# A change to a kernel

A Trainium2 kernel in raw Bass. Each change is traced through the code before it is run; then its result is given, and at the end why.

## The inputs

The reference program's inputs, by name, type and shape:

~~~text
x: float32 [64, 32, 256]
cond_2048: float32 [64, 256]
L0_cond_ada_w: float32 [256, 1536]
L0_cond_ada_b: float32 [1536]
L0_cond_qkv_w: float32 [256, 6144]
L0_cond_qkv_b: float32 [6144]
L0_cond_out_w: float32 [2048, 256]
L0_cond_out_b: float32 [256]
L0_cond_ffn_w1: float32 [256, 1024]
L0_cond_ffn_b1: float32 [1024]
L0_cond_ffn_w2: float32 [1024, 256]
L0_cond_ffn_b2: float32 [256]
L1_cond_W_ih: float32 [256, 768]
L1_cond_W_hh: float32 [256, 768]
L1_cond_b_ih: float32 [768]
L1_cond_b_hh: float32 [768]
L2_cond_rms_weight: float32 [256]
L2_cond_Wk: float32 [256, 256]
L2_cond_Wo: float32 [256, 256]
L2_cond_ln_gamma: float32 [256]
L2_cond_ln_beta: float32 [256]
L3_cond_coupling: float32 [256, 256]
L3_cond_bias: float32 [256]
~~~

## The kernel

This version passes the check below. Parts that the changes do not touch are left out, as marked.

~~~python
import numpy as np
import concourse.bass as bass
from concourse import mybir
F32 = mybir.dt.float32
F32R = mybir.dt.float32r
BF16 = mybir.dt.bfloat16
ACT = mybir.ActivationFunctionType
ALU = mybir.AluOpType
AX = mybir.AxisListType
P = 128
B, T, D = 64, 32, 256
KC = D // P
TOK = B * T
NG = 4
GT = TOK // NG
# ... lines 16 to 18 left out
HEADS, DH = 16, 128
NU = 4
HU = HEADS // NU
# ... lines 22 to 24 left out
NBLK, BLK = 8, T // 8
DT, EPSILON, ALPHA, BETA, CLAMP = 0.01, 0.08, 0.7, 0.8, 20.0
# ... lines 27 to 29 left out
A_ = EPSILON * C_
# ... lines 31 to 34 left out
K5 = 1 - (A_ * BETA / 3) * (1 + 2 * K2 + 2 * K3 + K4)
# ... lines 36 to 51 left out
SOFT = ("max", "sub", "sum", "recip", "norm", "tr0", "tr1", "tr2", "tr3")
# ... lines 53 to 62 left out
RK_ACT = ("V5", "th1a", "th1b", "sq1", "V4", "th2a", "th2b", "sq2", "th3a", "th3b", "sq3", "Da", "Db", "th4a", "th4b",
          "sq4", "V3")
RK_DVE = ("q", "U2", "Z2", "w1", "q2a", "q2b",
          "t3", "s1", "Z3", "w2", "q3a", "q3b",
          "s2", "Z4", "s3", "w3", "q4a", "q4b",
          "s4", "P", "w4", "E1", "qa", "qb")
RK_POOL = ("store", "U4", "m", "b4", "U3")
POOL_DVE = ("score_vec", "wo_sum", "wqr", "wo_mean", "wo_c", "copy7", "scaled06", "resid06", "score06", "max06", "scaled7", "resid7", "score7",
# ... lines 71 to 82 stand in the diff
    return 1 + at(step, RK_POOL, name) - (1 if step >= 0 else 0)
def build(nc, xT, cond, ada_w, qkv_w, out_w, ffn_w1, ffn_w2, w_ih, w_hh, wk, wo, coup, vecs, out):
    from contextlib import ExitStack
    ctx = ExitStack()
    base = (nc.sbuf_base + 127) // 128 * 128
# ... lines 88 to 99 left out
    with ctx:
        x_all, ada, vec, cnd, ones, eps_t, gb, idle, perm = row(
            base, ("x_all", [P, KC, TOK], F32), ("ada", [P, 12, B], F32), ("vec", [P, NVEC], F32),
            ("cnd", [P, KC, B], F32), ("ones", [P, P], F32),
# ... lines 104 to 114 left out
        sq0, xc0, sq1, xc1, x_end = row(x_off, ("sq0", [P, KC, GT], F32), ("xc0", [P, KC, GT], F32),
# ... lines 116 to 129 left out
        (xtb, xtb_end) = row(a_w, ("xtb", [P, KC, T + 1, B], F32))
        (xorig, fc, fsq, frs, gel, ysc, ih_raw, hh, ih_hi, ih_lo, wk_sb, wo_sb, cp, blk, blk_part, f_end) = row(
            xtb_end, ("xorig", [P, KC, TOK], F32), ("fc", [P, KC, GT], F32),
            ("fsq", [P, KC, GT], F32), ("frs", [P, GT], F32), ("gel", [P, 2, GT], F32), ("ysc", [P, KC, GT], F32),
            ("ih_raw", [P, KC, 3 * D], F32), ("hh", [P, KC, 3 * D], F32),
            ("ih_hi", [P, KC, 3 * D], F32R), ("ih_lo", [P, KC, 3 * D], F32R),
            ("wk_sb", [P, KC, D], F32), ("wo_sb", [P, KC, D], F32), ("cp", [P, KC, D], F32),
# ... lines 137 to 142 left out
        (frs4, s_r2, s_sc, s_out1, s_at, s_wb, s_wb1, l_end) = row(
            perm + 32 * KB, ("frs4", [P, T, B], F32), ("s_r2", [P, NBLK * B], F32), ("s_sc", [P, NBLK, B], F32), ("s_out1", [P, NBLK, B], F32), ("s_at", [P, NBLK, B], F32),
            ("s_wb", [P, NBLK, B], F32), ("s_wb1", [P, NBLK, B], F32))
        assert l_end <= perm + 80 * KB and y_end == perm + 80 * KB
        yt, yt2, _ = row(perm, ("yt", [P, KC, T, B], F32), ("yt2", [P, KC, T, B], F32))
        (wqr, wo_c, wo_m, s_mx, s_rs, att, awo_sb, blk_old, s_end) = row(
            perm + 80 * KB, ("wqr", [P, KC, P], F32), ("wo_c", [P, KC, D], F32), ("wo_m", [P, KC], F32), ("s_mx", [P, 2, B], F32),
            ("s_rs", [P, NBLK * B], F32), ("att", [P, KC, B], F32), ("awo_sb", [P, KC, B], F32), ("blk_old", [P, KC, B], F32))
        keys, keys2, k_end = row(xtb_end + 24 * KB, ("keys", [P, KC, NBLK * B], F32), ("keys2", [P, KC, NBLK * B], F32))
        assert g_end <= a_w and s_end <= perm + 88 * KB and k_end <= xtb_end + 32 * KB
        RKN = ("q", "qraw", "q2", "q3", "q4", "w", "w4", "Z2", "Z3", "Z4", "E1", "U3", "U4", "V3", "V4", "m", "b4", "P", "D0", "D1", "D2", "th0", "th1")
        rk = {}
        off = xtb_end
        for n in RKN:
            rk[n], off = place("rk_" + n, [P, KC, B], F32, off)
        cpc, ident, db, off = row(off, ("cpc", [P, KC, D], F32), ("ident", [P, P], F32), ("db", [P, 8], F32))
        assert off <= xtb_end + 24 * KB
        ps = ctx.enter_context(nc.psum_tensor("ps", [P, 8, 512], F32))
        PJ = (0, 1)
        SB = 2
        OB = (3, 4)
        YB = (5, 6)
        TB = 7
        UP = (PJ[0], PJ[1], SB)
        ACC = (OB, YB, OB, PJ)
        def up_bank(k):
            return UP[k % 3] if k < MC * (NG - 1) else (*YB, SB)[k % 3]
        RK_PSUM = (("t3", 0, 0), ("U2", 0, 1), ("s1", 0, 2), ("s2", 0, 3),
                   ("s3", 0, 2), ("s4", 0, 3), ("qsq", 1, 0), ("V5", 6, 0))
        for n, bank, slot in RK_PSUM:
            rk[n] = ps[:, bank, KC * B * slot:KC * B * (slot + 1)].rearrange("p (c b) -> p c b", b=B)
# ... lines 174 to 180 stand in the diff
        ld_w = [sem(f"ld_w{i}") for i in range(2)]
        ld_ffn = [sem(f"ld_ffn{i}") for i in range(2)]
        ld_stage, ld_late, ld_early = sem("ld_stage"), sem("ld_late"), sem("ld_early")
        hi0, mod0, ld_ada2 = sem("hi0"), sem("mod0"), sem("ld_ada2")
        consts, ada_mm, ada_dn, w_hi0, w_rdy, pool_w, wo_rdy = (sem(n) for n in (
# ... lines 186 to 194 left out
            "l2_pe", "l2_dve", "l2_act", "l2_pool", "m_hi_s", "m_lo_s", "fw_1", "fw_2"))
        l2_mod, acc_done, ld_xo, xo_done, new_rows, y_old_hi, y_old, gb_done = (sem(n) for n in (
            "l2_mod", "acc_done", "ld_xo", "xo_done", "new_rows", "y_old_hi", "y_old", "gb_done"))
        up_done, gel_done, glo_done, down_done, fgate, ffn_out = (sem(n) for n in (
            "up_done", "gel_done", "glo_done", "down_done", "fgate", "ffn_out"))
# ... lines 200 to 208 stand in the diff
        def col(name, i):
            return vec[:, VEC[name] + i:VEC[name] + i + 1]
        def ada_rows(which, g, c=None):
            lo = 2 * which
            bs = bass.ds(g * GB, GB) if not isinstance(g, int) else slice(g * GB, g * GB + GB)
            if c is not None:
                return ada[:, lo + c, bs].unsqueeze(2).to_broadcast([P, GB, T])
            return ada[:, lo:lo + 2, bs].unsqueeze(3).to_broadcast([P, KC, GB, T])
# ... lines 217 to 225 left out
        def gate2(g, c, n):
            return ada[:, 2 * GATE2 + c, g * GB:g * GB + GB].unsqueeze(2).to_broadcast([P, GB, n])
        def batch_part(tile, c, lo, hi):
            return tile[:, c, 0:GT].rearrange("p (t b) -> p t b", b=B)[:, :, lo:hi]
        def quarter(tile, j, c=None):
            rows = tile[:, :, 8 * j:8 * j + 8, :]
            return rows.rearrange("p c t b -> p c (t b)") if c is None else rows[:, c].rearrange("p t b -> p (t b)")
        def by_row(tile, j):
            return tile[:, 8 * j:8 * j + 8, :].rearrange("p t b -> p (t b)").unsqueeze(1).to_broadcast([P, KC, GT])
# ... lines 235 to 241 left out
        def _(sp):
# ... lines 243 to 280 left out
            for i in range(4):
                sp.wait_ge(rk_pool, rk_pool_count(8 * (i + 1), "store") if i < 3 else len(RK_POOL) * T)
                sp.dma_start(out[:, :, 8 * i:8 * i + 8, :], xtb[:, :, 8 * i:8 * i + 8, :]).then_inc(stored, 16)
            sp.wait_ge(stored, 64)
        @block.tensor
        def _(pe):
# ... lines 287 to 299 left out
            def stat_of_sum(src, s):
                pe.matmul(ps[:, TB, :], ones[:, :], src, start=True, stop=True).then_inc(s, 1)
# ... lines 302 to 492 left out
            def input_gates(j, lo, hi):
                for i in range(lo, hi):
# ... lines 495 to 508 left out
                    r = pe.matmul(ps[:, PJ[n % 2], :], (ih_hi if term != 1 else ih_lo)[:, c, ms],
                                  (y_hi if term != 2 else y_lo)[:, c, js], start=i % 6 == 0, stop=i % 6 == 5)
                    if i % 6 == 5:
                        r.then_inc(gi_mm, 1)
            def state_tile(t, part, c, k, bank, twice=True):
                ms = slice((KC * part + c) * P, (KC * part + c) * P + P)
                h_ = ht[:, t % 2, k, :]
                if twice:
# ... lines 517 to 528 stand in the diff
                for k in range(KC):
                    r = pe.matmul(ps[:, PJ[c], 0:OLD * B], wk_sb[:, k, c * P:c * P + P],
                                  blk[:, k, 0:OLD, :].rearrange("p n b -> p (n b)"), start=k == 0, stop=k == KC - 1)
                r.then_inc(p_keys, 1)
            def score_old(k):
                pe.wait_ge(p_act, at(0, POOL_ACT, f"square{k}"))
                r = pe.matmul(ps[:, PJ[0], 0:OLD * B], wqr[:, k, :], keys[:, k, 0:OLD * B], start=k == 0, stop=k == KC - 1)
                if k == KC - 1:
                    r.then_inc(p_pe, 1)
            def rms_old():
                for k in range(KC):
                    r = pe.matmul(ps[:, PJ[1], 0:OLD * B], ones[:, :], keys2[:, k, 0:OLD * B], start=k == 0, stop=k == KC - 1)
                r.then_inc(p_pe, 1)
            def pool_ahead(t):
# ... lines 543 to 550 stand in the diff
                if t in (28, 29):
                    keys_old(t - 28)
                if t == 30:
                    score_old(0)
                if t == 31:
# ... lines 556 to 586 left out
            def keys7_mm():
                pe.wait_ge(blk7, 1)
                for c in range(KC):
                    for k in range(KC):
                        r = pe.matmul(ps[:, SB, c * B:c * B + B], wk_sb[:, k, c * P:c * P + P], blk[:, k, OLD, :],
                                      start=k == 0, stop=k == KC - 1)
                r.then_inc(p_keys, 1)
            def score7():
                pe.wait_ge(p_dve, at(0, POOL_DVE, "copy7"))
                for k in range(KC):
                    r = pe.matmul(ps[:, OB[1], 0:B], wqr[:, k, :], keys[:, k, OLD * B:], start=k == 0, stop=k == KC - 1)
                r.then_inc(p_pe, 1)
            def rms7():
                pe.wait_ge(p_act, at(0, POOL_ACT, "square7"))
# ... lines 601 to 631 stand in the diff
                return ap.unsqueeze(1).to_broadcast([P, 2, B])
            def coupled(k, c, kk, first, last):
                th, w = rk[f"th{k % 2}"][:, kk, :], cpc[:, kk, c * P:c * P + P]
                if last:
                    return pe.matmul(ps[:, RK_BANK[k % 2][c], 0:B], w, th, start=first, stop=last)
                return pe.matmul(ps[:, RK_BANK[k % 2][c], 0:2 * B], w, twice(th), start=first, stop=last)
            def linear(k, z):
                for c in range(KC):
# ... lines 640 to 646 stand in the diff
                tanh_done(t, k, "b")
                coupled(k, 0, 1, False, True).then_inc(rk_pe, 1)
                coupled(k, 1, 0, False, False)
                coupled(k, 1, 1, False, True).then_inc(rk_pe, 1)
            def chunks_together(t, k):
                tanh_done(t, k, "a")
                coupled(k, 0, 0, False, False)
                coupled(k, 1, 0, False, False)
# ... lines 655 to 667 stand in the diff
            for t in range(T):
                if t:
                    pe.wait_ge(rk_dve, RK_START + at(t - 1, RK_DVE, "E1"))
                    linear(1, "E1")
                    chunks_together(t, 1)
# ... lines 673 to 686 left out
        def _(act):
# ... lines 688 to 690 left out
            def ln_sqrt(g):
# ... lines 692 to 696 left out
                act.activation(rs[:, :], ps[:, TB, :], ACT.Sqrt, bias=eps_t[:, 0:1]).then_inc(ln_act, 1)
            def high(g):
                act.wait_ge(ln_pool, 3 * g)
                act.activation(x_hi[g % 2][:, :, :], xc[g % 2][:, :, :], ACT.Copy).then_inc(x1_hi, 1)
            def query(n, u, h):
# ... lines 702 to 706 left out
                act.activation(qk[:, 0, h % 2, :], ps[:, PJ[0], :], ACT.Identity,
                               bias=col("qkv_b", HU * u + h)).then_inc(act_evac, 1)
            def value(n, i):
# ... lines 710 to 712 left out
                act.activation(V[:, i, :], ps[:, PJ[0], :], ACT.Copy).then_inc(act_evac, 1)
            def exp(U):
                act.wait_ge(soft, len(SOFT) * U + 2)
                act.activation(Pr[:, :, :], Pr[:, :, :], ACT.Exp, scale=DH ** -0.5).then_inc(exp_done, 1)
            def out_high(U, u, h):
                act.wait_ge(pv_done, 1 + 4 * U + h + 1)
                act.wait_ge(out_done, 1 + 4 * U + max(h - 1, 0))
                act.activation(o_hi[:, h % 2, :], ps[:, OB[h % 2], :], ACT.Identity,
                               bias=col("qkv_b", 2 * HEADS + HU * u + h)).then_inc(ohi_done, 1)
            def first_high(kc, src):
                act.wait_ge(ld_w[kc], 16)
                act.activation(W_hi[:, 0, kc, :, :].rearrange("p a b -> p (a b)"), src[:, :, :].rearrange("p a b -> p (a b)"),
                               ACT.Copy).then_inc(w_hi0, 1)
# ... lines 726 to 731 left out
            for c in range(KC):
                act.wait_ge(mod0, 4 + c)
                act.activation(x_hi[0][:, c, :], xc[0][:, c, :], ACT.Copy).then_inc(hi0, 1)
# ... lines 735 to 743 left out
            def l2_sqrt(g):
# ... lines 745 to 747 left out
                act.activation((frs if g else rs)[:, :], ps[:, TB, :], ACT.Sqrt, bias=eps_t[:, 0:1]).then_inc(l2_act, 1)
            def m_high(g):
# ... lines 750 to 755 left out
                for c in range(KC):
                    act.wait_ge(*((l2_mod, at(g - 1, LN2_MOD, f"shift{c}")) if g else (l2_pool, 3)))
                    act.activation(m_hi[g % 2][:, c, :], (fc if g else xc[0])[:, c, :], ACT.Copy).then_inc(m_hi_s, 1)
            def hidden(k):
# ... lines 760 to 763 left out
                act.activation(gel[:, k % 2, :], ps[:, up_bank(k), :], ACT.Gelu, bias=col("ffn_b1", m)).then_inc(gel_done, 1)
                if g:
                    act.wait_ge(*((down_done, (MC - 1) * (g - 1) + m + 1) if m < MC - 1 else (acc_done, KC * g)))
                act.activation(g_hi[:, m, :], ps[:, up_bank(k), :], ACT.Gelu, bias=col("ffn_b1", m)).then_inc(gel_done, 1)
# ... lines 768 to 814 left out
            for k in range(4, MC * NG):
# ... lines 816 to 823 left out
                if m == 6 and g == NG - 2:
                    act.wait_ge(ld_late, 80)
                    act.activation(ih_hi[:, :, :], ih_raw[:, :, :], ACT.Copy).then_inc(iw_hi, 1)
# ... lines 827 to 831 left out
            def gates_out(j, n):
                m = n if j else FIRST_GATES[n]
                act.wait_ge(gi_mm, 6 * j + n + 1)
                act.activation(gi[:, m, 8 * j:8 * j + 8, :].rearrange("p t b -> p (t b)"), ps[:, PJ[n % 2], :],
                               ACT.Identity, bias=gb[:, m:m + 1]).then_inc(gi_act, 1)
            def recur(t):
# ... lines 838 to 844 left out
                def keep_out(c):
                    act.activation(zcg[:, c, :], az[:, c, :], ACT.Sigmoid, scale=-1.0).then_inc(gru_act, 1)
# ... lines 847 to 872 left out
                if t in (29, 30):
                    c = t - 29
                    act.wait_ge(p_keys, c + 1)
                    act.activation(keys[:, c, 0:OLD * B], ps[:, PJ[c], 0:OLD * B], ACT.Copy).then_inc(p_act, 1)
                    act.activation(keys2[:, c, 0:OLD * B], ps[:, PJ[c], 0:OLD * B], ACT.Square).then_inc(p_act, 1)
            def first_tanh():
                act.wait_ge(rk_dve, RK_START - 1)
                for c in range(KC):
                    act.activation(rk["th1"][:, c, :], rk["qraw"][:, c, :], ACT.Tanh).then_inc(rk_th0, 1)
            def first_scaled():
                for name, factor in (("V3", K3), ("V4", K4)):
                    act.activation(rk[name][:, :, :], rk["P"][:, :, :], ACT.Copy, scale=factor).then_inc(rk_first, 1)
                act.activation(rk["w4"][:, :, :], rk["qraw"][:, :, :], ACT.Square, scale=(C_ / 3) ** 0.5).then_inc(rk_first, 1)
# ... lines 886 to 892 left out
            def act_event(name):
                return at(0, POOL_ACT, name)
            def inverse_rms(cols, bank, matmul, ln):
                act.wait_ge(p_pe, at(0, POOL_PE, matmul))
                act.activation(s_rs[:, cols], ps[:, bank, 0:cols.stop - cols.start], ACT.Ln, bias=eps_t[:, 0:1]).then_inc(p_act, 1)
                act.wait_ge(p_act, act_event(ln))
                act.activation(s_rs[:, cols], s_rs[:, cols], ACT.Exp, scale=-0.5).then_inc(p_act, 1)
                act.wait_ge(p_act, act_event(ln) + 1)
                act.activation(s_r2[:, cols], s_rs[:, cols], ACT.Square).then_inc(p_act, 1)
            act.preload_act_table_set(LOG_EXP)
            inverse_rms(slice(0, OLD * B), PJ[1], "rms06", "ln06")
# ... lines 904 to 948 stand in the diff
                def tanhs(k, src, step, names):
                    for c in range(KC):
                        if step >= 0:
                            dve_done(names[c], step)
                        act.activation(rk[f"th{k % 2}"][:, c, :], rk[src][:, c, :], ACT.Tanh).then_inc(rk_act, 1)
                def square(src, factor):
                    act.activation(rk["qsq"][:, :, :], rk[src][:, :, :], ACT.Square, scale=factor ** 0.5).then_inc(rk_act, 1)
                if t:
                    dve_done("P", t - 1)
                    scaled("V5", K5)
                    tanhs(1, "qraw", t - 1, ("qa", "qb"))
                    dve_done("q")
                    square("q", C_ / 3)
# ... lines 962 to 968 stand in the diff
                drive(t + 2)
                tanhs(4, "q4", t, ("q4a", "q4b"))
                square("q4", C_ / 9)
                dve_done("P")
                scaled("V3", K3)
        @block.vector
        def _(dve):
            start_counts(dve, "dve")
            dve.memset(idle[:, :], 0.0)
            dve.memset(ones[:, :], 1.0 / D)
            dve.memset(eps_t[:, :], LN_EPS).then_inc(consts, 1)
            def ln_center(g):
# ... lines 981 to 985 left out
                dve.tensor_tensor(xc[g % 2][:, :, :], group(x_all, g),
                                  ps[:, TB, :].unsqueeze(1).to_broadcast([P, KC, GT]), ALU.subtract).then_inc(ln_dve, 1)
            def ln_recip(g):
                dve.wait_ge(ln_act, 2 * g + 2)
                dve.reciprocal(rs[:, :], rs[:, :]).then_inc(ln_dve, 1)
# ... lines 991 to 993 left out
            def key(n, u, h):
# ... lines 995 to 997 left out
                dve.tensor_scalar(qk[:, 1, h % 2, :], ps[:, PJ[1], :], col("qkv_b", HEADS + HU * u + h), None,
                                  ALU.add).then_inc(dve_evac, 1)
            def value(n, i):
# ... lines 1001 to 1003 left out
                dve.tensor_copy(V[:, i, :], ps[:, PJ[1], :]).then_inc(dve_evac, 1)
            def out_low(U, u, h):
                dve.wait_ge(ohi_done, 4 * U + h + 1)
                dve.scalar_tensor_tensor(o_lo[:, h % 2, :], ps[:, OB[h % 2], :], col("qkv_b", 2 * HEADS + HU * u + h),
                                         o_hi[:, h % 2, :].bitcast(F32), ALU.add, ALU.subtract).then_inc(olo_done, 1)
# ... lines 1009 to 1012 left out
            def soft_a(U):
# ... lines 1014 to 1018 left out
                dve.tensor_tensor(Pr[:, :, :], S, mx[:, :].unsqueeze(2).to_broadcast(whole), ALU.subtract).then_inc(soft, 1)
            def soft_b(U):
# ... lines 1021 to 1023 left out
                dve.reciprocal(sm[:, :], sm[:, :]).then_inc(soft, 1)
                soft_wait(U, "recip")
                dve.tensor_tensor(Pr[:, :, :], Pr[:, :, :], sm[:, :].unsqueeze(2).to_broadcast(whole), ALU.mult).then_inc(soft, 1)
# ... lines 1027 to 1032 left out
            def l2_center(g):
# ... lines 1034 to 1038 left out
                dve.tensor_tensor((fc if g else xc[0])[:, :, :], group(x_all, g),
                                  ps[:, TB, :].unsqueeze(1).to_broadcast([P, KC, GT]), ALU.subtract).then_inc(l2_dve, 1)
            def l2_recip(g):
                dve.wait_ge(l2_act, 2 * g + 2)
                f = frs if g else rs
                dve.reciprocal(f[:, :], f[:, :]).then_inc(l2_dve, 1)
# ... lines 1045 to 1048 left out
            def l2_modulate(g, which, op, needs):
                for c in range(KC):
                    dve.wait_ge(l2_mod, at(g - 1, LN2_MOD, needs[c]))
                    rows = by_batch(fc[:, c, :])
                    dve.tensor_tensor(rows, rows, ada_rows(which, g, c), op).then_inc(l2_mod, 1)
# ... lines 1054 to 1066 left out
            def gate(g):
# ... lines 1068 to 1070 left out
                for c in range(KC):
                    if c:
                        dve.wait_ge(gate_done, 1 + at(g, GATE, "add0"))
                    dve.scalar_tensor_tensor(by_batch(scratch), by_batch(ps[:, YB[c], :]), col("out_b", c),
                                             ada_rows(GATE1, g, c), ALU.add, ALU.mult).then_inc(gate_done, 1)
                    dve.wait_ge(gate_done, 1 + at(g, GATE, f"gate{c}"))
                    dve.tensor_tensor(group(x_all, g, c), group(x_all, g, c), scratch, ALU.add).then_inc(gate_done, 1)
# ... lines 1078 to 1173 left out
            def ffn_gate(g):
                for c in range(KC):
# ... lines 1176 to 1178 left out
                    dve.scalar_tensor_tensor(by_batch(ysc[:, c, :]), by_batch(ps[:, ACC[g][c], :]), col("ffn_b2", c),
                                             gate2(g, c, T), ALU.add, ALU.mult).then_inc(fgate, 1)
            for k in range(4, MC * NG):
# ... lines 1182 to 1200 left out
                if m == 7 and g == NG - 2:
# ... lines 1202 to 1204 left out
                    dve.tensor_tensor(gb[:, 0:4], vec[:, VEC["b_ih"]:VEC["b_ih"] + 4], vec[:, VEC["b_hh"]:VEC["b_hh"] + 4],
                                      ALU.add).then_inc(gb_done, 1)
            dve.wait_ge(up_done, MC * NG)
            dve.tensor_copy(ht[:, 0, :, :], cnd[:, :, :]).then_inc(h0, 1)
            def tail_gate(c, rows, n):
                dve.scalar_tensor_tensor(rows(ysc[:, c, :]), rows(ps[:, ACC[NG - 1][c], :]), col("ffn_b2", c),
                                         gate2(NG - 1, c, n), ALU.add, ALU.mult).then_inc(fgate, 1)
# ... lines 1212 to 1216 left out
            for c in range(KC):
                dve.wait_ge(fgate, KC * (NG - 1) + c + 1)
                dve.tensor_tensor(xtb[:, c, 0:8, B - GB:B].rearrange("p t b -> p b t"), first_rows(ysc[:, c, :]),
                                  first_rows(group(xorig, NG - 1, c)), ALU.add).then_inc(new_rows, 1)
# ... lines 1221 to 1227 left out
            def step(name, r):
                r.then_inc(p_dve, 1)
            def done(name):
                dve.wait_ge(p_dve, at(0, POOL_DVE, name))
# ... lines 1232 to 1238 left out
            step("wo_c", dve.tensor_tensor(wo_c[:, :, :], wo_sb[:, :, :], wo_m[:, :].unsqueeze(2).to_broadcast([P, KC, D]),
                                           ALU.subtract))
            def prepare_rk(t):
                if t == 1:
                    dve.wait_ge(ffn_out, KC * NG)
                    dve.tensor_scalar(db[:, 0:KC], vec[:, VEC["l3_bias"]:VEC["l3_bias"] + KC], C_, -C_ * SHIFT, ALU.mult,
                                      ALU.add).then_inc(db_done, 1)
# ... lines 1246 to 1249 left out
                if t == 4:
                    dve.tensor_scalar(rk["P"][:, :, :], cnd[:, :, :], C_, -C_ * SHIFT, ALU.mult, ALU.add).then_inc(rk_dve, 1)
            def center(j, c):
                dve.wait_ge(p_mean, j + 1)
                dve.tensor_tensor(quarter(yt, j, c), quarter(xtb, j, c), ps[:, MEAN_BANK[j], :], ALU.subtract).then_inc(p_cen, 1)
            dve.wait_ge(h0, 1)
            def recur(t):
# ... lines 1257 to 1265 left out
                def pre_r(c):
                    pe_(f"r{c}")
                    dve.tensor_tensor(ar[:, c, :], ps[:, R_BANK[c], 0:B], gate(0, c), ALU.add).then_inc(gru_dve, 1)
                def pre_z(c):
                    pe_(f"z{c}")
                    dve.tensor_tensor(az[:, c, :], ps[:, Z_BANK[c], 0:B], gate(1, c), ALU.add).then_inc(gru_dve, 1)
                def r_hn(c):
                    pe_(f"hn{c}")
                    act_(f"r{c}")
                    dve.scalar_tensor_tensor(rn[:, c, :], ps[:, N_BANK[c], 0:B], col("b_hh", 4 + c), rg[:, c, :],
                                             ALU.add, ALU.mult).then_inc(gru_dve, 1)
                def pre_n(c):
                    mine(f"r_hn{c}")
                    dve.tensor_tensor(pn[:, c, :], rn[:, c, :], gate(2, c), ALU.add).then_inc(gru_dve, 1)
# ... lines 1280 to 1285 left out
                def state(c):
                    if t > 1:
                        dve.wait_ge(gru_out, t - 1)
                    mine(f"zc_n{c}")
                    dve.tensor_tensor(new[:, c, :], zn[:, c, :], zh[:, c, :], ALU.add).then_inc(gru_dve, 1)
# ... lines 1291 to 1317 left out
            dve.wait_ge(blk_done, 3 * NBLK)
            dve.wait_ge(gru_dve, len(GRU_DVE) * T)
            dve.tensor_tensor(blk[:, :, OLD, :], blk_old[:, :, :], ht[:, T % 2, :, :], ALU.add).then_inc(blk7, 1)
# ... lines 1321 to 1323 left out
            def act_done_(name):
                dve.wait_ge(p_act, at(0, POOL_ACT, name))
            resid = s_wb[:, :, :].rearrange("p n b -> p (n b)")
            def scored(part, cols, score_ps, rms_ps):
                act_done_(f"inv{part}")
                dve.wait_ge(p_pe, at(0, POOL_PE, f"score{part}"))
                step(f"scaled{part}", dve.tensor_tensor(scores_[:, cols], score_ps, s_rs[:, cols], ALU.mult))
                act_done_(f"sq{part}")
                step(f"resid{part}", dve.scalar_tensor_tensor(resid[:, cols], rms_ps, LN_EPS, s_r2[:, cols], ALU.add, ALU.mult))
                done(f"resid{part}")
                step(f"score{part}", dve.scalar_tensor_tensor(scores_[:, cols], resid[:, cols], 3.0, scores_[:, cols],
                                                              ALU.subtract, ALU.mult))
            dve.wait_ge(p_keys, KC + 1)
            step("copy7", dve.tensor_copy(keys[:, :, OLD * B:], ps[:, SB, 0:KC * B].rearrange("p (c b) -> p c b", b=B)))
            scored("06", old, ps[:, PJ[0], 0:OLD * B], ps[:, PJ[1], 0:OLD * B])
            done("score06")
            step("max06", dve.reduce_max(s_mx[:, 1, :], s_sc[:, 0:OLD, :].rearrange("p n b -> p b n"), axis=AX.X))
            scored("7", new, ps[:, OB[1], 0:B], ps[:, OB[0], 0:B])
            done("score7")
            step("score_max", dve.tensor_tensor(s_mx[:, 1, :], s_mx[:, 1, :], s_sc[:, OLD, :], ALU.max))
            done("score_max")
            step("score_sub", dve.tensor_tensor(s_at[:, :, :], s_sc[:, :, :], s_mx[:, 1, :].unsqueeze(1).to_broadcast(spread),
                                                ALU.subtract))
            act_done_("exp")
            dve.wait_ge(p_pe, at(0, POOL_PE, "blocks0"))
            step("mul0", dve.tensor_tensor(s_wb[:, :, :], ps[:, BLK_OUT[0], :].rearrange("p (n b) -> p n b", b=B), s_at[:, :, :],
                                           ALU.mult))
            done("mul0")
            step("att0", dve.reduce_sum(att[:, 0, :], s_wb[:, :, :].rearrange("p n b -> p b n"), axis=AX.X))
# ... lines 1353 to 1359 stand in the diff
            step("awo", dve.tensor_tensor(awo, att[:, :, :], sum_inverse, ALU.mult))
            dve.tensor_tensor(awo_sb[:, :, :], att[:, :, :], sum_inverse, ALU.mult).then_inc(p_awo, 1)
            done("awo")
            def add_att(j):
                dve.wait_ge(p_cen, 2 * j + 2)
                for c in range(KC):
                    rows = yt[:, c, 8 * j:8 * j + 8, :]
                    r = dve.tensor_tensor(rows, rows, awo[:, c, :].unsqueeze(1).to_broadcast([P, 8, B]), ALU.add)
                r.then_inc(p_y, 1)
# ... lines 1369 to 1374 stand in the diff
            dve.wait_ge(p_dev, 2)
            for c in range(KC):
                r = dve.scalar_tensor_tensor(quarter(yt, 0, c), quarter(yt, 0, c), col("ln_gamma", c), ps[:, VAR_BANK[0], :],
                                             ALU.mult, ALU.mult)
            r.then_inc(p_norm, 1)
            dve.wait_ge(p_norm, 1)
            dve.wait_ge(p_beta, 1)
            dve.tensor_tensor(quarter(xtb, 0), quarter(xtb, 0), quarter(yt, 0), ALU.add).then_inc(rk0, 1)
            r_ = {n: rk[n][:, :, :] for n in rk}
            STT = dve.scalar_tensor_tensor
            M, Ad, Su = ALU.mult, ALU.add, ALU.subtract
            dve.wait_ge(rk_dve, RK_START - 1)
            dve.wait_ge(rk_act, 2)
            dve.tensor_tensor(r_["E1"], r_["D0"], r_["P"], Su).then_inc(rk_dve, 1)
            for t in range(T):
                def mine(name, step=t):
                    dve.wait_ge(rk_dve, RK_START + at(step, RK_DVE, name))
                def pool(name, step=t):
                    dve.wait_ge(rk_pool, rk_pool_count(step, name))
                def act_done(name):
                    dve.wait_ge(rk_act, RK_ACT_START + at(t, RK_ACT, name))
# ... lines 1396 to 1398 left out
                def half(name, c):
                    return rk[name][:, c, :]
                def inc(r):
                    r.then_inc(rk_dve, 1)
                if t:
                    mine("qb", t - 1)
                    inc(dve.tensor_scalar(r_["q"], r_["qraw"], CLAMP, -CLAMP, ALU.min, ALU.max))
# ... lines 1406 to 1412 stand in the diff
                if t:
                    act_done("sq1")
                else:
                    dve.wait_ge(rk_first, 1 + RK_FIRST.index("sq1"))
                inc(STT(r_["w"], r_["qsq" if t else "w4"], -(C_ + 1), r_["q"], Ad, M))
# ... lines 1418 to 1423 left out
                if t == 0:
                    dve.wait_ge(rk_first, 1 + RK_FIRST.index("V5"))
                inc(STT(r_["s1"], r_["q"], W1, r_["V5"], M, Ad))
# ... lines 1427 to 1449 left out
                inc(dve.tensor_scalar(r_["P"], r_["s4"], C_ * (CLAMP - SHIFT), C_ * (-CLAMP - SHIFT), ALU.min, ALU.max))
# ... lines 1451 to 1461 left out
        def _(pool):
            TT, TS = pool.tensor_tensor, pool.tensor_scalar
            def modulate(buf, factors, which_scale, which_shift, g, s_dve, s_pool, before=0):
                pool.wait_ge(s_dve, 2 * (g + before) + 2)
                TT(buf[:, :, :], buf[:, :, :], factors[:, :].unsqueeze(1).to_broadcast([P, KC, GT]), ALU.mult).then_inc(s_pool, 1)
# ... lines 1467 to 1477 left out
            def split(hi, lo, src):
                nonlocal n
                pool.wait_ge(*((ld_stage, 16 * n) if n else (ld_early, 16)))
                TS(hi, src, 1.0, 0.0, ALU.mult, ALU.add).then_inc(pool_w, 1)
                pool.wait_ge(pool_w, 2 * n + 1)
                TT(lo, src, hi.bitcast(F32), ALU.subtract).then_inc(pool_w, 1)
# ... lines 1484 to 1492 left out
            def sum_inputs(g, to):
                TT(to[:, 0, :], group(x_all, g, 0), group(x_all, g, 1), ALU.add).then_inc(x_sum, 1)
            def sum_squares(of, squares, count):
                pool.wait_ge(squares, count)
                TT(of[:, 0, :], of[:, 0, :], of[:, 1, :], ALU.add).then_inc(sq_sum, 1)
# ... lines 1498 to 1513 left out
            def ffn_high(hi, src, ld, unit, s_w):
                pool.wait_ge(ld, 16)
                pool.wait_ge(proj_done, 12 * (NU * (NG - 1) + unit))
                TS(hi[:, :, :], src[:, :, :], 1.0, 0.0, ALU.mult, ALU.add).then_inc(s_w, 1)
            def ffn_low(lo, hi, src, unit, s_w):
                pool.wait_ge(proj_done, 12 * (NU * (NG - 1) + unit))
                pool.wait_ge(s_w, 1)
                TT(lo[:, :, :], src[:, :, :], hi[:, :, :].bitcast(F32), ALU.subtract).then_inc(s_w, 1)
            def with_input(g):
# ... lines 1523 to 1525 left out
                TT(group(xorig, g), group(xorig, g), group(x_all, g), ALU.add).then_inc(xo_done, 1)
            def finish(g, t0=0):
                rows = by_batch if t0 == 0 else other_rows
                for c in range(KC):
                    pool.wait_ge(fgate, KC * g + c + 1 + (KC if t0 else 0))
                    pool.wait_ge(xo_done, g + 1)
                    TT(xtb[:, c, t0:T, g * GB:g * GB + GB].rearrange("p t b -> p b t"), rows(ysc[:, c, :]),
                       rows(group(xorig, g, c)), ALU.add).then_inc(ffn_out, 1)
# ... lines 1534 to 1574 left out
            def split_row(t):
                bs = slice(B * t, B * t + B)
                pool.tensor_copy(y_hi[:, :, bs], xtb[:, :, t, :]).then_inc(y_part, 1)
                pool.wait_ge(y_part, 1 + t - 2 * 8 + 1)
                TT(y_lo[:, :, bs], xtb[:, :, t, :], y_hi[:, :, bs].bitcast(F32), ALU.subtract).then_inc(y_split, 1)
            def keep_state(t):
                row_ = xtb[:, :, t, :]
                if t == T - 1:
                    pool.wait_ge(blk_done, 3 * NBLK - 1)
                    TT(blk_old[:, :, :], blk_part[:, :, :], row_, ALU.add).then_inc(blk_done, 1)
                    pool.wait_ge(blk_done, 3 * NBLK)
                pool.wait_ge(gru_dve, at(t, GRU_DVE, "h1"))
                TT(row_, row_, ht[:, (t + 1) % 2, :, :], ALU.add).then_inc(gru_out, 1)
                n, i = t // BLK, t % BLK
                if i and t < T - 1:
                    pool.wait_ge(gru_out, t + 1)
                    if i > 1:
                        pool.wait_ge(blk_done, (BLK - 1) * n + i - 1)
                    so_far = xtb[:, :, t - 1, :] if i == 1 else blk_part[:, :, :]
                    to = blk_part[:, :, :] if i < BLK - 1 else blk[:, :, n, :]
                    TT(to, so_far, row_, ALU.add).then_inc(blk_done, 1)
# ... lines 1596 to 1601 left out
            pool.memset(xtb[:, :, T, :], 0.0)
            r_ = {n: rk[n][:, :, :] for n in rk}
            pool.memset(r_["m"], 1.0).then_inc(id_ones, 1)
            pool.wait_ge(id_ones, 1)
            pool.affine_select(ident[:, :], rk["m"][:, :, :].rearrange("p c b -> p (c b)"), [[-1, P]], ALU.is_equal, 0.0, base=0,
                               channel_multiplier=1).then_inc(id_done, 1)
            def add_beta(j):
                pool.wait_ge(p_cen, 2 * j + 2)
# ... lines 1610 to 1630 stand in the diff
                if i < 4:
                    TS(y, y, col("ln_gamma", c), col("ln_beta", c), ALU.mult, ALU.add).then_inc(p_late, 1)
                    return
                r = TT(x, x, y, ALU.add).then_inc(p_late, 1)
                if i == 5:
                    pool.wait_ge(p_late, n + 1)
                    pool.sem_inc(p_fin, 1)
            pool.wait_ge(rk_first, 1 + RK_FIRST.index("V3"))
            pool.wait_ge(rk_act, 2)
            TT(r_["U3"], r_["D0"], r_["V3"], ALU.subtract).then_inc(rk_pool, 1)
            pool.wait_ge(rk0, 1)
            def keep(t):
                if t in (8, 16, 24):
                    pool.wait_ge(p_fin, t // 8)
                pool.wait_ge(rk_dve, RK_START + at(t + 1, RK_DVE, "q"))
                TT(xtb[:, :, t, :], xtb[:, :, t, :], r_["q"], ALU.add).then_inc(rk_pool, 1)
            for t in range(T):
# ... lines 1648 to 1650 left out
                def act_(name):
                    pool.wait_ge(rk_act, RK_ACT_START + at(t, RK_ACT, name))
# ... lines 1653 to 1656 left out
                else:
                    pool.wait_ge(rk_first, 1 + RK_FIRST.index("V4"))
                TT(r_["U4"], drow, r_["V4"], ALU.subtract).then_inc(rk_pool, 1)
                dve_("q2b")
                TT(r_["m"], r_["q2"], r_["q"], ALU.subtract).then_inc(rk_pool, 1)
                pool.wait_ge(rk_pool, rk_pool_count(t, "m"))
                TT(r_["b4"], r_["U4"], r_["m"], ALU.add).then_inc(rk_pool, 1)
# ... lines 1664 to 1666 left out
                if t + 1 < T:
                    act_("V3")
                    TT(r_["U3"], dnext, r_["V3"], ALU.subtract).then_inc(rk_pool, 1)
# ... lines 1670 to 1703 left out
~~~

## The check

Each version is built for the chip and then run in the instruction-level simulator with its race detector on. The run must end, and the outputs must be finite and agree with the reference within bounds. A version can fail by a data race, a semaphore race, a deadlock, NaN or inf, wrong values, a read of memory that it has not written, or a refusal by the build. The simulator fills memory that was never written with NaN and refuses most reads of bytes that still belong to an earlier tile.

## Change 1, to the kernel above

~~~diff
--- before.py
+++ after.py
@@ -71,12 +71,12 @@
             "score_max", "score_sub",
             "mul0", "att0", "att1", "recip", "awo")
 POOL_PE = ("score06", "rms06", "score7", "rms7", "blocks0", "blocks1", "sum")
-POOL_ACT = ("copy0", "square0", "copy1", "square1", "ln06", "inv06", "sq06", "square7", "ln7", "inv7", "sq7", "blocks1", "exp")
-RK_FIRST = ("V3", "V4", "sq1", "V5")
+POOL_ACT = ("copy0", "square0", "copy1", "square1", "ln06", "inv06", "sq06", "square7", "ln7", "inv7", "sq7", "exp", "blocks1")
+RK_FIRST = ("V3", "V4", "sq1", "V5", "D1a", "D1b")
 LOG_EXP, EXP_TANH = "natural_log_exp_and_others", "exp_and_others"
 OLD = NBLK - 1
 RK_START = 3
-RK_ACT_START = 4 - 5
+RK_ACT_START = 2 - 5
 def at(step, events, name):
     return step * len(events) + events.index(name) + 1
 def rk_pool_count(step, name):
@@ -174,7 +174,7 @@
         RK_BANK = ((SB, OB[0]), (OB[1], YB[0]))
         R_BANK, Z_BANK, N_BANK = (SB, OB[0]), (OB[1], YB[0]), (YB[1], TB)
         BLK_OUT = (TB, SB)
-        MEAN_BANK, VAR_BANK = (*PJ, *YB), (*OB, *PJ)
+        MEAN_BANK, VAR_BANK = (*PJ, *PJ), (OB[0], TB, *PJ)
         def sem(name):
             return ctx.enter_context(nc.semaphore(name))
         ld_x, ld_x0, ld_v, ld_ada = sem("ld_x"), sem("ld_x0"), sem("ld_v"), sem("ld_ada")
@@ -200,9 +200,9 @@
         iw_hi, iw_lo, y0_hi, y0_lo, y_part, y_split, gi_mm, gi_act = (sem(n) for n in (
             "iw_hi", "iw_lo", "y0_hi", "y0_lo", "y_part", "y_split", "gi_mm", "gi_act"))
         h0, gru_pe, gru_act, gru_dve, gru_out = (sem(n) for n in ("h0", "gru_pe", "gru_act", "gru_dve", "gru_out"))
-        p_pe, p_dve, p_act, p_keys, p_mean, p_cen, p_y, p_sq, p_var, p_dev, p_norm, p_beta, p_fin, blk_done, blk7, p_y1, p_awo, p_late, p_mul1 = (
+        p_pe, p_dve, p_act, p_keys, p_mean, p_cen, p_y, p_sq, p_var, p_dev, p_norm, p_beta, p_fin, blk_done, blk7, p_y1, p_awo, p_late, p_mul1, p_pair = (
             sem(n) for n in ("p_pe", "p_dve", "p_act", "p_keys", "p_mean", "p_cen", "p_y", "p_sq", "p_var", "p_dev",
-                             "p_norm", "p_beta", "p_fin", "blk_done", "blk7", "p_y1", "p_awo", "p_late", "p_mul1"))
+                             "p_norm", "p_beta", "p_fin", "blk_done", "blk7", "p_y1", "p_awo", "p_late", "p_mul1", "p_pair"))
         rk_pe, rk_act, rk_dve, rk_pool, rk0, db_done, id_ones, id_done, stored = (sem(n) for n in (
             "rk_pe", "rk_act", "rk_dve", "rk_pool", "rk0", "db_done", "id_ones", "id_done", "stored"))
         rk_th0, rk_first = sem("rk_th0"), sem("rk_first")
@@ -517,12 +517,15 @@
                     return pe.matmul(ps[:, bank[c], 0:2 * B], hh[:, k, ms], h_.unsqueeze(1).to_broadcast([P, 2, B]),
                                      start=k == 0, stop=k == KC - 1)
                 return pe.matmul(ps[:, bank[c], 0:B], hh[:, k, ms], h_, start=k == 0, stop=k == KC - 1)
+            def mean_part(j, c):
+                pe.wait_ge(gru_out, 8 * (j + 1))
+                r = pe.matmul(ps[:, MEAN_BANK[j], :], ones[:, :], xtb[:, c, 8 * j:8 * j + 8, :].rearrange("p t b -> p (t b)"),
+                              start=c == 0, stop=c == KC - 1)
+                if c == KC - 1:
+                    r.then_inc(p_mean, 1)
             def mean_mm(j):
-                pe.wait_ge(gru_out, 8 * (j + 1))
-                for c in range(KC):
-                    r = pe.matmul(ps[:, MEAN_BANK[j], :], ones[:, :], xtb[:, c, 8 * j:8 * j + 8, :].rearrange("p t b -> p (t b)"),
-                                  start=c == 0, stop=c == KC - 1)
-                r.then_inc(p_mean, 1)
+                for c in range(KC):
+                    mean_part(j, c)
             def keys_old(c):
                 pe.wait_ge(blk_done, 3 * OLD)
                 pe.wait_ge(p_cen, 2 * c + 2)
@@ -543,8 +546,9 @@
                 if t == 24:
                     pe.wait_ge(gi_act, 6 * NG)
                     pe.wait_ge(p_dve, at(0, POOL_DVE, "wo_c"))
-                if t in (24, 25):
-                    mean_mm(t - 24)
+                    mean_mm(0)
+                if t in (25, 26):
+                    mean_part(1, t - 25)
                 if t == 27:
                     pe.wait_ge(p_cen, 2)
                     keep_warm(WARM_GRU, PJ[0])
@@ -601,31 +605,28 @@
                 for k in range(KC):
                     r = pe.matmul(ps[:, OB[0], 0:B], ones[:, :], keys2[:, k, OLD * B:], start=k == 0, stop=k == KC - 1)
                 r.then_inc(p_pe, 1)
-            def blocks_out(c):
-                for k in range(KC):
-                    r = pe.matmul(ps[:, BLK_OUT[c], :], wo_c[:, k, c * P:c * P + P],
-                                  blk[:, k, :, :].rearrange("p n b -> p (n b)"), start=k == 0, stop=k == KC - 1)
-                r.then_inc(p_pe, 1)
+            def blocks_out(c, k):
+                r = pe.matmul(ps[:, BLK_OUT[c], :], wo_c[:, k, c * P:c * P + P],
+                              blk[:, k, :, :].rearrange("p n b -> p (n b)"), start=k == 0, stop=k == KC - 1)
+                if k == KC - 1:
+                    r.then_inc(p_pe, 1)
             def weight_sum():
                 pe.wait_ge(id_done, 1)
                 pe.wait_ge(p_act, at(0, POOL_ACT, "exp"))
                 pe.wait_ge(p_dve, at(0, POOL_DVE, "scaled7"))
                 for n in range(NBLK):
-                    r = pe.matmul(ps[:, OB[1], 0:B], ident[:, :], s_at[:, n, :], start=n == 0, stop=n == NBLK - 1)
+                    r = pe.matmul(ps[:, OB[0], 0:B], ident[:, :], s_at[:, n, :], start=n == 0, stop=n == NBLK - 1)
                 r.then_inc(p_pe, 1)
-            keys7_mm()
-            score7()
-            rms7()
-            blocks_out(0)
-            blocks_out(1)
-            weight_sum()
-            mean_mm(2)
-            mean_mm(3)
-            for j in range(4):
+            def variance(j):
+                rows = yt2[:, :, 8 * j:8 * j + 8, :]
+                if j in (1, 2):
+                    pe.wait_ge(p_pair, j)
+                    pe.matmul(ps[:, VAR_BANK[j], :], ones[:, :], rows[:, 0].rearrange("p t b -> p (t b)"), start=True,
+                              stop=True).then_inc(p_var, 1)
+                    return
                 pe.wait_ge(p_sq, j + 1)
                 for c in range(KC):
-                    r = pe.matmul(ps[:, VAR_BANK[j], :], ones[:, :],
-                                  yt2[:, c, 8 * j:8 * j + 8, :].rearrange("p t b -> p (t b)"),
+                    r = pe.matmul(ps[:, VAR_BANK[j], :], ones[:, :], rows[:, c].rearrange("p t b -> p (t b)"),
                                   start=c == 0, stop=c == KC - 1)
                 r.then_inc(p_var, 1)
             def twice(ap):
@@ -640,7 +641,6 @@
                     pe.matmul(ps[:, RK_BANK[k % 2][c], 0:2 * B], ident[:, :], twice(rk[z][:, c, :]), start=True, stop=False)
             def tanh_done(t, k, half):
                 pe.wait_ge(rk_act, RK_ACT_START + at(t, RK_ACT, f"th{k}{half}"))
-            pe.wait_ge(id_done, 1)
             def chunks_in_turn(t, k):
                 tanh_done(t, k, "a")
                 coupled(k, 0, 0, False, False)
@@ -655,13 +655,24 @@
                 tanh_done(t, k, "b")
                 coupled(k, 0, 1, False, True).then_inc(rk_pe, 1)
                 coupled(k, 1, 1, False, True).then_inc(rk_pe, 1)
+            keys7_mm()
+            blocks_out(0, 0)
+            score7()
+            rms7()
+            blocks_out(0, 1)
+            blocks_out(1, 0)
+            blocks_out(1, 1)
+            pe.wait_ge(rk_th0, KC)
+            pe.wait_ge(p_dve, at(0, POOL_DVE, "scaled7"))
+            for c in range(KC):
+                coupled(1, c, 0, True, False)
+                coupled(1, c, 1, False, False)
+            weight_sum()
+            mean_mm(2)
+            mean_mm(3)
+            for j in range(4):
+                variance(j)
             def first_evaluation():
-                pe.wait_ge(rk_th0, KC)
-                pe.wait_ge(p_dev, 3)
-                pe.wait_ge(p_cen, 6)
-                for c in range(KC):
-                    coupled(1, c, 0, True, False)
-                    coupled(1, c, 1, False, False)
                 pe.wait_ge(rk_dve, RK_START)
                 for c in range(KC):
                     pe.matmul(ps[:, RK_BANK[1][c], 0:B], ident[:, :], rk["E1"][:, c, :], start=False, stop=True).then_inc(rk_pe, 1)
@@ -904,45 +915,43 @@
             act.wait_ge(p_dve, at(0, POOL_DVE, "copy7"))
             act.activation(keys2[:, :, OLD * B:], keys[:, :, OLD * B:], ACT.Square).then_inc(p_act, 1)
             inverse_rms(slice(OLD * B, NBLK * B), OB[0], "rms7", "ln7")
+            act.wait_ge(p_dve, at(0, POOL_DVE, "score_sub"))
+            act.activation(s_at[:, :, :], s_at[:, :, :], ACT.Exp).then_inc(p_act, 1)
             act.wait_ge(p_pe, at(0, POOL_PE, "blocks1"))
             act.activation(s_out1[:, :, :].rearrange("p n b -> p (n b)"), ps[:, BLK_OUT[1], :], ACT.Copy).then_inc(p_act, 1)
-            act.wait_ge(p_dve, at(0, POOL_DVE, "score_sub"))
-            act.activation(s_at[:, :, :], s_at[:, :, :], ACT.Exp).then_inc(p_act, 1)
+            act.activation(rk["V5"][:, :, :], rk["P"][:, :, :], ACT.Copy, scale=K5).then_inc(rk_first, 1)
             def squares(j):
-                act.wait_ge(*((p_y1, j) if j in (1, 2) else (p_y, 1 + j // 3)))
+                act.wait_ge(*((p_y1, 1) if j == 1 else (p_y, max(j, 1))))
                 act.activation(quarter(yt2, j), quarter(yt, j), ACT.Square).then_inc(p_sq, 1)
-            def log_var(j, n=1):
-                f4 = frs4[:, 8 * j:8 * (j + n), :].rearrange("p t b -> p (t b)")
-                act.wait_ge(p_var, j + n)
-                act.activation(f4, ps[:, VAR_BANK[j]:VAR_BANK[j] + n, :].rearrange("p j n -> p (j n)"), ACT.Ln,
+            def log_var(j):
+                act.wait_ge(p_var, j + 1)
+                act.activation(frs4[:, 8 * j:8 * j + 8, :].rearrange("p t b -> p (t b)"), ps[:, VAR_BANK[j], :], ACT.Ln,
                                bias=eps_t[:, 0:1]).then_inc(p_dev, 1)
             def inverse_dev(j):
                 f4 = frs4[:, 8 * j:8 * j + 8, :].rearrange("p t b -> p (t b)")
-                act.wait_ge(p_dev, (1, 3, 4, 4)[j])
+                act.wait_ge(p_dev, (1, 3, 4, 5)[j])
                 act.activation(f4 if j else ps[:, VAR_BANK[j], :], f4, ACT.Exp, scale=-0.5).then_inc(p_dev, 1)
             def drive(t):
                 if t in (8, 16, 24):
                     act.wait_ge(p_fin, t // 8)
                 for c in range(KC):
                     act.activation(rk[f"D{t % 3}"][:, c, :], xtb[:, c, min(t, T), :], ACT.Identity, scale=C_,
-                                   bias=db[:, c:c + 1]).then_inc(rk_act, 1)
+                                   bias=db[:, c:c + 1]).then_inc(rk_first if t == 1 else rk_act, 1)
             def scaled(name, factor):
                 act.activation(rk[name][:, :, :], rk["P"][:, :, :], ACT.Copy, scale=factor).then_inc(rk_act, 1)
             squares(0)
             squares(1)
+            squares(2)
             log_var(0)
             inverse_dev(0)
-            squares(2)
             squares(3)
             log_var(1)
-            act.wait_ge(p_cen, 8)
-            act.activation(rk["V5"][:, :, :], rk["P"][:, :, :], ACT.Copy, scale=K5).then_inc(rk_first, 1)
+            log_var(2)
             act.wait_ge(db_done, 1)
             act.wait_ge(rk0, 1)
             drive(0)
-            log_var(2, 2)
+            log_var(3)
             act.preload_act_table_set(EXP_TANH)
-            drive(1)
             for t in range(T):
                 def dve_done(name, step=t):
                     act.wait_ge(rk_dve, RK_START + at(step, RK_DVE, name))
@@ -962,7 +971,9 @@
                     scaled("V4", K4)
                 tanhs(2, "q2", t, ("q2a", "q2b"))
                 square("q2", C_ / 3)
-                if 1 <= t + 1 <= 3:
+                if t == 0:
+                    drive(1)
+                if t < 3:
                     inverse_dev(t + 1)
                 tanhs(3, "q3", t, ("q3a", "q3b"))
                 square("q3", 2 * C_ / 3)
@@ -1353,7 +1364,7 @@
             dve.wait_ge(p_mul1, 1)
             step("att1", dve.reduce_sum(att[:, 1, :], s_wb1[:, :, :].rearrange("p n b -> p b n"), axis=AX.X))
             dve.wait_ge(p_pe, at(0, POOL_PE, "sum"))
-            step("recip", dve.reciprocal(s_mx[:, 0, :], ps[:, OB[1], 0:B]))
+            step("recip", dve.reciprocal(s_mx[:, 0, :], ps[:, OB[0], 0:B]))
             done("recip")
             awo = ps[:, SB, 0:KC * B].rearrange("p (c b) -> p c b", b=B)
             sum_inverse = s_mx[:, 0, :].unsqueeze(1).to_broadcast([P, KC, B])
@@ -1369,6 +1380,7 @@
             add_att(0)
             center(2, 0)
             center(2, 1)
+            add_att(2)
             center(3, 0)
             center(3, 1)
             add_att(3)
@@ -1406,7 +1418,7 @@
                 else:
                     inc(dve.tensor_copy(r_["q"], r_["qraw"]))
                 if t == 0:
-                    dve.wait_ge(p_dev, 4)
+                    dve.wait_ge(p_dev, 5)
                 inc(STT(r_["U2"], r_["P"], -K2, r_[f"D{t % 3}"], M, Ad))
                 mine("U2")
                 inc(STT(r_["Z2"], r_["q"], 1 - A_ * C_, r_["U2"], M, Ad))
@@ -1610,21 +1622,22 @@
                 for c in range(KC):
                     r = TS(quarter(xtb, j, c), quarter(xtb, j, c), col("ln_beta", c), None, ALU.add)
                 r.then_inc(p_beta, 1)
+            add_beta(0)
             pool.wait_ge(p_act, at(0, POOL_ACT, "exp"))
             TT(s_wb1[:, :, :], s_out1[:, :, :], s_at[:, :, :], ALU.mult).then_inc(p_mul1, 1)
-            add_beta(0)
             pool.wait_ge(p_awo, 1)
+            for c in range(KC):
+                rows = yt[:, c, 8:16, :]
+                r = TT(rows, rows, awo_sb[:, c, :].unsqueeze(1).to_broadcast([P, 8, B]), ALU.add)
+            r.then_inc(p_y1, 1)
             for j in (1, 2):
-                pool.wait_ge(p_cen, 2 * j + 2)
-                for c in range(KC):
-                    rows = yt[:, c, 8 * j:8 * j + 8, :]
-                    r = TT(rows, rows, awo_sb[:, c, :].unsqueeze(1).to_broadcast([P, 8, B]), ALU.add)
-                r.then_inc(p_y1, 1)
+                pool.wait_ge(p_sq, j + 1)
+                TT(quarter(yt2, j, 0), quarter(yt2, j, 0), quarter(yt2, j, 1), ALU.add).then_inc(p_pair, 1)
             def late_rows(n):
                 j, i = 1 + n // 6, n % 6
                 c, y, x = i % KC, quarter(yt, j, i % KC), quarter(xtb, j, i % KC)
                 if i < 2:
-                    pool.wait_ge(p_dev, 4 + j)
+                    pool.wait_ge(p_dev, 5 + j)
                     TT(y, y, frs4[:, 8 * j:8 * j + 8, :].rearrange("p t b -> p (t b)"), ALU.mult).then_inc(p_late, 1)
                     return
                 pool.wait_ge(p_late, n - 1)
~~~

### Trace

1. The hunks in order.
- Names: `POOL_ACT` swaps "exp" and "blocks1"; `RK_FIRST` gains "D1a", "D1b"; `RK_ACT_START` goes from 4-5 to 2-5.
- Banks: `MEAN_BANK` (0,1,5,6) becomes (0,1,0,1); `VAR_BANK` (3,4,0,1) becomes (3,7,0,1).
- Semaphore `p_pair` is added.
- PE: `mean_part` spreads quarter 1 over t = 25, 26.
- PE: `blocks_out(c, k)` is split; `weight_sum` moves from bank 4 to bank 3; `variance(j)` has a one-matmul form for j = 1, 2; the first `coupled` matmuls move before `weight_sum`; two waits and a bare `id_done` wait go.
- ACT: Exp before the `s_out1` copy; `V5` earlier; squares and logs reordered; `drive(1)` moves into step 0 on `rk_first`.
- DVE: `recip` reads bank 3; `add_att(2)` is added; the `p_dev` wait becomes 5.
- Pool: `add_beta(0)` first, `awo` added only to quarter 1, pair sums of `yt2`, the `p_dev` wait becomes 5 + j.

2. `RK_ACT_START`. Before the loop `rk_act` now gets 2 increments, from `drive(0)`. Step 0 skips V5, th1a, th1b, sq1, V4. Its first event, th2a, is `at` = 6, so the wait is 2 - 5 + 6 = 3, the third increment. At t = 1, V5 is 18, so 15; step 0 supplies 12 increments after 2, total 14, and V5 is the 15th. The count closes.

3. `rk_first`. The order is V3, V4, sq1, then V5 as fourth, then D1a, D1b as fifth and sixth. `1 + RK_FIRST.index("V5")` is 4. V5 lies in bank 6, which neither new bank tuple uses. This holds, with the call of `first_scaled` in lines left out.

4. Is D1 read before it is written? `drive(1)` in step 0 stands before `tanhs(3, ...)` on ACT. Pool's U3 for the next step waits `act_("V3")`, which is later in the same ACT queue. DVE's E1 of step 0 follows q4a and q4b, whose RK evaluation uses th3. The Trainium skill says the ScalarE queue is strict FIFO and that engine-attached updates fire on completion; D1 precedes the increments those waits count. The step-0 DVE waits for q4 are in lines left out, but nothing printed contradicts the order.

5. `p_dev`. The order is log 0 (1), inverse 0 (2), log 1 (3), log 2 (4), log 3 (5), then inverses 1, 2, 3 as 6, 7, 8. `(1, 3, 4, 5)[j]` matches each log. `late_rows` waits 5 + j: 6 for j = 1, 8 for j = 3. DVE's U2 writes bank 0 after 5, so log 2 has read bank 0 and log 3 bank 1. Closed.

6. Bank 4. `score7` writes it and DVE `scaled7` reads it; the early `coupled(1, 0, ...)` waits for `scaled7`. Its other half is bank 5, which no mean uses now, so the dropped `p_cen` 6 and `p_dev` 3 waits have no remaining bank to guard. The inputs are `th1` (guarded by `rk_th0`) and `cpc`, whose writer is in lines left out.

7. Bank 3. `rms7` is read by ACT ln7 and DVE resid7. `weight_sum` waits for exp, which follows score_sub and hence both. `recip` reads bank 3 after "sum". `variance(0)` waits `p_sq` 1, from `squares(0)`, from `add_att(0)`, after recip. Closed.

8. Bank 7 and the pairs. `blocks_out(0, k)` fills bank 7, and DVE mul0 reads it before awo. `variance(1)` waits `p_pair` 1, and Pool reaches that only after `p_awo`. Pool adds the halves of `yt2` after `p_sq` 2 and 3; squares run 0, 1, 2, 3, so the counts fit. `add_att(0)`, (2), (3) bring `p_y` to 1, 2, 3, and `max(j, 1)` asks 1, 2, 3. Quarter 1's dropped `p_cen` wait is covered if its centers precede awo on DVE; their calls are in lines left out, but keys_old(1) requires `p_cen` 4 before that.

9. Banks 0 and 1. `mean_mm(2)` and `mean_mm(3)` follow `weight_sum`, which waits for exp; scaled06, resid06 and ln06 precede it. `variance(2)` comes after `add_att(2)`, hence after center(2) has read bank 0. `variance(3)` waits `p_sq` 4, hence after center(3). Closed.

10. The split `blocks_out` keeps `p_pe` order: score7, rms7, blocks0 (at k = 1), blocks1, sum. Between blocks_out(0, 0) and (0, 1) stand groups in banks 4 and 3, so no start flag clears bank 7. This agrees with `POOL_PE`.

11. Consumers of the `POOL_ACT` swap. ACT issues Exp, then
`act.activation(s_out1[...], ps[:, BLK_OUT[1], :], ACT.Copy).then_inc(p_act, 1)`.
In the new tuple "exp" is 12 and "blocks1" is 13. PE and DVE wait for exp and read `s_at`: correct. Pool does
`pool.wait_ge(p_act, at(0, POOL_ACT, "exp"))`
`TT(s_wb1[:, :, :], s_out1[:, :, :], s_at[:, :, :], ALU.mult)`.
Before the change exp was 13, after the copy, so one wait covered both inputs. Now it is 12, and the copy is the 13th. Does another Pool wait cover `s_out1`? `add_beta(0)` in front waits only `p_cen` 2, a DVE count. The next wait, `p_awo`, comes after the TT. Nothing orders ACT's write of `s_out1` before Pool's read.

12. Is the overlap real? When Exp completes, `p_act` becomes 12 and Pool may start, while ACT is only beginning the 512-column copy. Even if Pool is late, no semaphore edge exists. There is a second effect: DVE's awo writes bank 2, which this same copy reads (`BLK_OUT[1]` = SB). Its chains to ACT were DVE's own exp wait, and att1, `p_mul1`, Pool's exp wait; `sum` also reaches back only to exp. So that bank access has lost its ordering too.

13. Ranking. The `s_out1` read is met first, in the attention tail, and is unordered on every schedule. Wrong values or stale bytes could follow, but the race detector is on and the access pair itself is the fault. No wait cycle was found in the printed lines. The forecast is a data race between ACT's `s_out1` copy and Pool's multiplication.

Verdict before the run: it fails with a data race (chance of passing: 4 in 100).

### Result

The version failed with a data race.

~~~text
RaceCondition: Single-core race (core 0)
READ(s_out1_126) without proper synchronization with prior op WRITE(s_out1_126) which is Activation instruction #572, but this READ is only synchronized with Activation instructions through #571.
Prior Instruction I-7347 : ACT Activation wait:S[p_pe]>=6 out=[dt.float32@s_out1_126_set:[[512, 128], [1, 512]]] in=[dt.float32@ps_set+1024:[[4096, 128], [1, 512]], 0, 1, 0] func=ActivationFunctionType.Copy  update:S[p_act]++1
Current Instruction I-12319 :  PL TensorTensor wait:S[p_act]>=12 out=[dt.float32@s_wb1_129_set:[[512, 128], [1, 512]]] in=[dt.float32@s_out1_126_set:[[512, 128], [1, 512]], dt.float32@s_at_127_set:[[512, 128], [1, 512]]] op=AluOpType.mult  update:S[p_mul1]++1
~~~

## Trying a fix

Steps 11 and 12 found this: Pool's `p_act` >= 12 is the moved "exp", Activation #571, while the `s_out1` copy is #572, event 13. Pool must wait for "blocks1", which covers both inputs, keeps Exp first, and restores bank 2's order through `p_mul1`.

~~~diff
--- before.py
+++ after.py
@@ -1624,5 +1624,5 @@
                 r.then_inc(p_beta, 1)
             add_beta(0)
-            pool.wait_ge(p_act, at(0, POOL_ACT, "exp"))
+            pool.wait_ge(p_act, at(0, POOL_ACT, "blocks1"))
             TT(s_wb1[:, :, :], s_out1[:, :, :], s_at[:, :, :], ALU.mult).then_inc(p_mul1, 1)
             pool.wait_ge(p_awo, 1)
~~~

Pool now waits for 13, so both `s_at` and `s_out1` are finished before the product, and DVE's `awo` write to bank 2 follows the copy through `p_mul1` and att1. The copy needs only `p_pe` 6, which PE reaches without Pool's product, so no wait cycle appears. No count moves. The risk left is a second fault hidden in the regrouped banks or in left-out lines. Chance of passing: 86 in 100.

The patched version passed the check.

The run confirms that waiting for "blocks1" is enough under the check; the patched version was not run on a chip. The patch cures the fault and gives up no needed overlap: Pool's product reads the copy's result, so it has to wait for it. Exp still precedes the copy, so the copy needs more than `p_pe` 6: it also stands behind Exp's wait for "score_sub". DVE issues "score_sub" before its wait for `p_mul1`, so this adds no wait cycle either. The hunks passed only together, so none is proven alone. The printed lines show no second place to mend.

## Why change 1 failed

The rule comes from the code and the message: a wait on `p_act` orders Pool only after the increments that it counts. Before the change, ACT issued the copy before Exp, so the wait for "exp" at 13 covered both inputs of the product. ScalarE is strict FIFO by the Trainium skill, so the later event covers the earlier one.

A chip could be harmed too: the skill's overview calls unsynced concurrent access to the same memory a real hazard, and Pool can start as soon as Exp completes, and may then read old bytes of `s_out1`. Not run on a chip.

The trace in hindsight. Step 11 decided it, and it holds. Step 12 named a second fault, the lost ordering of the bank 2 write by `awo` after the copy; the message does not reach it, and the patched version does not have it, since `p_mul1` now follows a wait that counts the copy. Steps 3, 4, 6 and 8 rested partly on left-out lines: the call of `first_scaled`, the step-0 q4 waits, the writer of `cpc`, the calls of `center`. The pass of the patched version, which keeps all the rest of the change, supports those closures under the check.

To carry over. When an instruction moves ahead of others on its engine, list each wait on its event and check whether the reader also relied on a result that it moved past, and whether another wait still covers that result. Follow the chains behind that wait as well, here to a PSUM bank.
